# A change to a kernel

A Trainium2 kernel in raw Bass. Each change is traced through the code before it is run; then its result is given, and at the end why.

## The inputs

From the reference program:

~~~python
kernel_name = 'mk_adaln_d2_jaxref_r8_e0b873'
~~~

The reference program's inputs, by name, type and shape:

~~~text
L0_attn_x: float32 [2, 1024, 512]
L0_attn_wq_a: float32 [128, 512]
L0_attn_q_a_ln_w: float32 [128]
L0_attn_wq_b: float32 [4096, 128]
L0_attn_wkv_a: float32 [96, 512]
L0_attn_kv_a_ln_w: float32 [32]
L0_attn_wkv_b: float32 [6144, 32]
L0_attn_wo: float32 [512, 4096]
L0_ffn_W_base: float32 [512, 512]
L0_ffn_b_base: float32 [512]
L0_ffn_W_router: float32 [8, 512]
L0_ffn_b_router: float32 [8]
L0_ffn_lora_A: float32 [8, 512, 16]
L0_ffn_lora_B: float32 [8, 16, 512]
L0_c: float32 [2, 512]
L0_wmod: float32 [512, 3072]
L1_attn_wq: float32 [512, 512]
L1_attn_wk: float32 [512, 16]
L1_attn_wv: float32 [512, 16]
L1_attn_wo: float32 [512, 512]
L1_ffn_W_base: float32 [512, 512]
L1_ffn_b_base: float32 [512]
L1_ffn_enc0: float32 [32, 512]
L1_ffn_enc1: float32 [8, 512]
L1_ffn_coefs0: float32 [3, 512, 32]
L1_ffn_coefs1: float32 [3, 512, 8]
L1_ffn_mask0: bool [3, 512, 32]
L1_ffn_mask1: bool [3, 512, 8]
L1_c: float32 [2, 512]
L1_wmod: float32 [512, 3072]
~~~

## The kernel

This version passes the check below. Parts that the changes do not touch are left out, as marked.

~~~python
import math
from contextlib import ExitStack
import numpy as np
import concourse.bass as bass
from concourse import mybir
F32 = mybir.dt.float32
F32R = mybir.dt.float32r
BF16 = mybir.dt.bfloat16
U8 = mybir.dt.uint8
I32 = mybir.dt.int32
ALU = mybir.AluOpType
ACT = mybir.ActivationFunctionType
AX_X = mybir.AxisListType.X
P = 128
B, S, D = 2, 1024, 512
C = D // P
H = 32
NOPE, ROPE, VD, LAT = 64, 64, 128, 32
RH = ROPE // 2
QA = 128
HD = 16
G = 4
NG = H // G
TILES = S // P
HALF = 512
# ... lines 26 to 37 left out
def semaphores(ctx, nc, prefix, names):
    return {name: ctx.enter_context(nc.semaphore(prefix + name)) for name in names.split()}
# ... lines 40 to 43 left out
HALVES = 2
TH = TILES // HALVES
def clear(nc, *groups):
    with nc.Block() as block:
        @block.sync
        def _(sp):
            for sems in groups:
                for sem in sems.values():
                    sp.sem_clear(sem)
# ... lines 53 to 79 left out
def opening(nc, k, t, x_in, scratch, s):
    with ExitStack() as ctx:
        sb = lambda n, sh, d=F32: ctx.enter_context(nc.sbuf_tensor("op_" + n, sh, d))
# ... lines 83 to 89 left out
        hi, lo = sb("hi", [P, 2 * P]), sb("lo", [P, 2 * P])
# ... lines 91 to 95 left out
        W = QA + LAT + ROPE
        GH = B * HALVES
        wa, xt, h_t = sb("wa", [P, C, W]), sb("xt", [P, GH, TH, D]), sb("h_t", [P, TH, C, P])
# ... lines 99 to 112 left out
        slot = lambda *what: ring[stream[what] % WSLOTS]
# ... lines 114 to 146 left out
        with nc.Block() as block:
            @block.sync
            def _(sp):
# ... lines 150 to 199 left out
                sp.dma_start(scratch["wout0"].rearrange("g p n -> p g n"), vo[:]).then_inc(s["vo_out"], 16)
# ... lines 201 to 205 left out
                sp.dma_start(scratch["w_feed1"].rearrange("(k p) n -> p k n", p=P), wj).then_inc(s["wj_out"], 16)
# ... lines 207 to 326 left out
            def _(act):
# ... lines 328 to 330 left out
                def rows_out(l, i):
# ... lines 332 to 336 left out
                    nc.scalar.activation(rows[:, i, :], bank("rows", l, i)[:, 0:2 * P], ACT.Copy).then_inc(s["rows_out"], 1)
# ... lines 338 to 355 left out
                def query_out(g):
                    act.wait_ge(s["lat_t_psum"], g + 1)
                    nc.scalar.activation(k.qa_t[:, g // HALVES, HALF * (g % HALVES):HALF * (g % HALVES + 1)], tq[:], ACT.Copy).then_inc(s["qat_done"], 1)
                def joined_out(g):
                    act.wait_ge(s["vo_psum"], g + 1)
                    nc.scalar.activation(vo[:, g, :], bank("vo", g)[:], ACT.Copy).then_inc(s["vo_done"], 1)
# ... lines 362 to 393 left out
            def _(dve):
                def statistics(g):
                    dve.wait_ge(x_in_sem[g], 16)
                    for i in range(TH):
                        nc.vector.bn_stats(st[:, g, i, :], xt[:, g, i, :]).then_inc(s["stats_done"], 1)
# ... lines 399 to 401 left out
                def normalise(g):
                    dve.wait_ge(s["std_done"], g + 1)
                    nc.vector.reciprocal(sd[:, g, 1], sd[:, g, 0]).then_inc(s["rstd_done"], 1)
                    dve.wait_ge(s["rstd_done"], g + 1)
                    for i in range(TH):
                        nc.vector.tensor_scalar(xt[:, g, i, :], xt[:, g, i, :], mv[:, g, i, 0:1], sd[:, g, 1, i, :],
                                                ALU.subtract, ALU.mult).then_inc(s["xn_done"], 1)
# ... lines 409 to 413 left out
                def clamp(l):
# ... lines 415 to 417 left out
                    nc.vector.tensor_scalar(hi[:], g, 0.25, None, ALU.max).then_inc(s["gate_max"], 1)
                    nc.vector.tensor_scalar(lo[:], g, -0.25, None, ALU.min).then_inc(s["gate_min"], 1)
                    dve.wait_ge(s["gate_max"], l + 1)
                    nc.vector.scalar_tensor_tensor(out=hi[:], in0=g, scalar=0.0, in1=hi[:], op0=ALU.is_ge, op1=ALU.mult).then_inc(s["gate_pos"], 1)
                    dve.wait_ge(s["gate_min"], l + 1)
                    nc.vector.scalar_tensor_tensor(out=lo[:], in0=g, scalar=0.0, in1=lo[:], op0=ALU.is_lt, op1=ALU.mult).then_inc(s["gate_neg"], 1)
                    dve.wait_ge(s["gate_pos"], l + 1)
                    dve.wait_ge(s["gate_neg"], l + 1)
                    nc.vector.tensor_tensor(grow[:, l, :], hi[:], lo[:], ALU.add).then_inc(s["gate_done"], 1)
                def rms(g):
# ... lines 428 to 439 left out
                    for kind, width in enumerate((QA, LAT)):
                        nc.vector.tensor_scalar(rr[:, g, 0, kind], ss[:, g, kind], 1.0 / width, RMS_EPS, ALU.mult, ALU.add).then_inc(s["ms_done"], 1)
                    if g == 0:
                        dve.wait_ge(s["small_in"], 64)
                    dve.wait_ge(s["raw_done"], 2 * (g + 1))
                    x1, x2 = raw[:, h, :, X1:X1 + RH], raw[:, h, :, X2:X2 + RH]
                    cs, sn = cos_n[:, TH * h:TH * (h + 1), :], sin_n[:, TH * h:TH * (h + 1), :]
                    for m, (a, c) in enumerate(((x1, cs), (x2, sn), (x2, cs), (x1, sn))):
                        nc.vector.tensor_tensor(tm[:, h, m], a, c, ALU.mult).then_inc(s["ropes_done"], 1)
# ... lines 449 to 454 left out
                    nc.vector.reciprocal(rr[:, g, 2], rr[:, g, 1]).then_inc(s["rr_done"], 1)
                    dve.wait_ge(s["rr_done"], g + 1)
                    nc.vector.tensor_tensor(cr[:, h], raw[:, h, :, QA:QA + LAT], rr[:, g, 2, 1].to_broadcast([P, TH, LAT]), ALU.mult).then_inc(s["c_done"], 1)
                    nc.vector.tensor_tensor(qa[:, h], raw[:, h, :, 0:QA], rr[:, g, 2, 0].to_broadcast([P, TH, QA]), ALU.mult).then_inc(s["qa_done"], 1)
                    dve.wait_ge(s["c_done"], g + 1)
                    for dst in (kk[:, h, :, 0:LAT], k.cn[:, b, TH * h:TH * (h + 1), :]):
                        nc.vector.tensor_tensor(dst, cr[:, h], kv_ln[:].unsqueeze(1).to_broadcast([P, TH, LAT]), ALU.mult).then_inc(s["cn_done"], 1)
# ... lines 462 to 465 left out
                    dve.wait_ge(s["khi_done"], g + 1)
                    nc.vector.tensor_tensor(k.klo[0:KR, b, cols], tk[0:KR, :], k.khi[0:KR, b, cols].bitcast(F32), ALU.subtract).then_inc(s["klo_done"], 1)
                def ropes():
                    dve.wait_ge(s["rope_in"], 16)
                    nc.vector.tensor_scalar(wq[:, :, 1:3, :], wq[:, :, 1:3, :], lnw[:, 0:1], SCALE0, ALU.mult, ALU.mult).then_inc(s["rope_done"], 1)
                def scaled():
                    dve.wait_ge(s["lat_psum"], 1)
                    for c in range(2):
                        nc.vector.tensor_scalar(wq[:, 4 * c:4 * c + 4, 0, :], bank("lat", c)[:].rearrange("p (g n) -> p g n", n=P),
                                                lnw[:, 0:1], SCALE0, ALU.mult, ALU.mult).then_inc(s["lat_done"], 1)
                def masked():
                    dve.wait_ge(s["jf_in"], 48)
                    nc.vector.tensor_copy(mf[:].rearrange("p e c r -> p (e c r)"), mw[:].rearrange("p e c r -> p (e c r)").bitcast(U8)).then_inc(s["mask_done"], 1)
                    dve.wait_ge(s["mask_done"], 1)
                    nc.vector.tensor_tensor(mf[:], mf[:], co[:], ALU.mult).then_inc(s["w_done"], 1)
# ... lines 481 to 484 left out
                def updated():
                    arrived(dve, "base")
                    dve.wait_ge(s["lat_psum"], 1)
                    for c in range(C):
                        dve.wait_ge(s["d_psum"], c + 1)
                        nc.vector.scalar_tensor_tensor(out=wj[:, c, :], in0=bank("d", c)[:], scalar=ADAPT, in1=slot("base")[:, c, :],
                                                       op0=ALU.mult, op1=ALU.add).then_inc(s["d_done"], 1)
# ... lines 492 to 494 left out
                nc.vector.reciprocal(sg[:], ex[:]).then_inc(s["sigm"], 1)
                dve.wait_ge(s["sigm"], 1)
                dve.wait_ge(s["zero_set"], 1)
                for l in range(2):
                    nc.vector.tensor_tensor(silu[:, l, :, 0:B], cin[:, l], sg[:, l], ALU.mult).then_inc(s["silu_done"], 1)
                statistics(0)
                normalise(0)
# ... lines 502 to 509 stand in the diff
                statistics(3)
                keys(0)
                normalise(3)
# ... lines 513 to 527 left out
UNITS = G * (4 + 8)
QUADS = UNITS // G
STEPS0 = B * NG
# ... lines 531 to 538 left out
MID_AT = {3: 2, 5: 3, 7: 3, 9: 2, 11: 2}
# ... lines 540 to 545 left out
FIRST_UNIT = [sum(UNITS_OF[:n]) for n in range(QUADS)]
# ... lines 547 to 551 left out
def quad_work(t, n):
# ... lines 553 to 557 left out
    lo = UNITS - sum(own.values()) + sum(own.get(i, 0) for i in range(n))
    pieces += [("max", t, u) for u in range(lo, lo + own.get(n, 0))]
    if t + 1 < STEPS0:
        lo = sum(ahead.get(i, 0) for i in range(n))
# ... lines 562 to 578 left out
def attention0(nc, k, s, opened, o_dram, sums, recips, next_loads):
    with ExitStack() as ctx:
        sb = lambda n, sh, d=F32: ctx.enter_context(nc.sbuf_tensor("at_" + n, sh, d))
# ... lines 582 to 590 left out
        u_sb, d_sb, spread = sb("u_sb", [P, 2, S]), sb("d_sb", [P, S]), sb("spread", [P, S])
        den = sb("den", [P, G * S // P])
# ... lines 593 to 622 left out
        with nc.Block() as block:
            @block.sync
            def _(sp):
                def first_queries(hf):
                    cols = slice(HALF * hf, HALF * (hf + 1))
                    for blk in range(3):
                        if blk == 0:
                            sp.wait_ge(s["lat_hi"], hf + 1)
                        if blk == 1:
                            sp.wait_ge(s["qhi_done"], 2 * hf + 2)
                        for j in range(G):
                            sp.dma_start(words(qhi[0][LAT * blk:LAT * (blk + 1), hf, j, :]), words(shi[LAT * j:LAT * (j + 1), blk, cols])
                                         ).then_inc(q_in[0] if hf else s["q_first"], 16)
                def queries(t):
# ... lines 637 to 649 left out
                def results(t):
                    sp.wait_ge(s["u_copied"], 4 * t + 4)
                    sp.dma_start(sums[t], d_sb[0:P:LAT, :]).then_inc(s["sum_out"], 16)
                    sp.wait_ge(s["sum_out"], 16 * (t + 1))
                    sp.dma_start(den[:], sums[t].rearrange("j (c e) -> (j c) e", e=G * S // P)).then_inc(s["sum_in"], 16)
                    sp.wait_ge(s["recip_done"], t + 1)
                    sp.dma_start(recips[t].rearrange("j (c e) -> (j c) e", e=G * S // P), den[:]).then_inc(s["recip_out"], 16)
                    sp.wait_ge(s["recip_out"], 16 * (t + 1))
                    if t >= 1:
                        sp.wait_ge(s["out_done"], t)
                    for j in range(G):
                        sp.dma_start(spread[LAT * j:LAT * (j + 1), :], recips[t][j:j + 1, :].to_broadcast([LAT, S])).then_inc(s["recip_in"], 16)
                def outcome(t):
                    sp.wait_ge(s["out_done"], t + 1)
                    sp.dma_start(o_dram[t], u_sb[:, t % 2, :]).then_inc(s["o_out"], 16)
# ... lines 665 to 683 left out
            def _(pool):
# ... lines 685 to 712 left out
                def normalise(t):
                    pool.wait_ge(s["recip_in"], 16 * G * (t + 1))
                    nc.gpsimd.tensor_tensor(u_sb[:, t % 2, :], u_sb[:, t % 2, :], spread[:], ALU.mult).then_inc(s["out_done"], 1)
# ... lines 716 to 742 left out
            def _(act):
                def copy_out(t, hf):
                    act.wait_ge(s["pv_done"], t * QUADS + (12 if hf else 4))
                    if hf == 0 and t >= 1:
                        act.wait_ge(s["sum_out"], 16 * t)
                    if hf == 0 and t >= 2:
                        act.wait_ge(s["o_out"], 16 * (t - 1))
                    nc.scalar.activation(d_sb[:, HALF * hf:HALF * (hf + 1)], dp[:], ACT.Copy).then_inc(s["u_copied"], 1)
                    nc.scalar.activation(u_sb[:, t % 2, HALF * hf:HALF * (hf + 1)], op[:], ACT.Copy).then_inc(s["u_copied"], 1)
                def maxima_out(t, half):
# ... lines 753 to 755 left out
                    nc.scalar.activation(mrow[:, half, :], bank("turn", t, half)[0:G * TILES // 2, 0:P], ACT.Copy, scale=-1.0).then_inc(s["mrow_done"], 1)
                    act.wait_ge(s["mrow_done"], 2 * t + half + 1)
                    act.dma_start(words(qhi[t % 2][MR:MR + 1, half, :, :]), words(mrow[:, half, :])).then_inc(row_in[half][t % 2], 16)
                def queries_hi(t, hf):
                    tm = terms(2 * t + hf)
                    act.wait_ge(s["rot_done"], 2 * (2 * t + hf) + 2)
                    if t >= 1:
                        moved(act, q_in, t - 1)
                    for r in range(2):
                        nc.scalar.activation(shi[:, 1 + r, HALF * hf:HALF * (hf + 1)], tm[:, r, :], ACT.Copy).then_inc(s["qhi_done"], 1)
                def exps(t, n):
                    c0 = columns(n) if UNITS_OF[n] == G else 0
                    for i in range(UNITS_OF[n]):
                        x = t * SCORES + FIRST_UNIT[n] + i
                        if x >= RING0:
                            before = x - RING0
                            held = max(m for m in range(QUADS) if FIRST_UNIT[m] <= before % SCORES)
                            act.wait_ge(s["pv_done"], before // SCORES * QUADS + held + 1)
# ... lines 774 to 793 left out
            def _(dve):
# ... lines 795 to 816 left out
                def projected(t, u):
                    hf, part = u // 3, u % 3
# ... lines 819 to 835 left out
                def reciprocal(t):
                    dve.wait_ge(s["sum_in"], 16 * (t + 1))
                    nc.vector.reciprocal(den[:], den[:]).then_inc(s["recip_done"], 1)
# ... lines 839 to 854 left out
            def _(pe):
# ... lines 856 to 915 left out
                def project_q(t, u):
                    hf, part = u // 3, u % 3
                    freed(pe, "queries", t, u)
                    nc.tensor.matmul(bank("queries", t, u)[:], k.wq[:, t % NG, part, :], k.qa_t[:, t // NG, HALF * hf:HALF * (hf + 1)],
                                     start=True, stop=True).then_inc(s["pj_ready"], 1)
# ... lines 921 to 926 left out
                for g in range(STEPS0 * QUADS):
# ... lines 928 to 936 left out
                    between = max(len(pieces) - MID_AT.get(n, 0), 0)
# ... lines 938 to 958 left out
RG = 64
MAXROW = 3 * HD
STEPS1 = B * NG
# ... lines 962 to 973 left out
ATT1 = ("q_in2 q_in3 m_in0 m_in1 m_in2 m_in3 sc_ready exp_done pv_done u_copied mx_ready mx_done mx_joined "
        "mt_ready mrow_done u_moved sum_out sum_in recip_done recip_out recip_in att_done w_hi w_lo")
ALL = B * TILES
GH = B * HALVES
OSLOTS, XSLOTS, HSLOTS = 6, 6, 6
# ... lines 979 to 1004 left out
AHEAD = "wo_in0 wo_in1 o_in0 o_in1 o_in2 o_in3"
NEXT_QUERIES = "q_in0 q_in1"
def projection(k):
    return k.early[:].rearrange("p (g n) -> p g n", g=NG)
def outcomes(k):
# ... lines 1010 to 1015 left out
MID = ("w_in qw_in gates_in0 gates_in1 x_in0 x_in1 o_in4 o_in5 x_out0 x_out1 x_out2 x_out3 x_out4 x_out5 "
# ... lines 1017 to 1020 left out
def middle(nc, k, t, x_in, x_mid, o_dram, q_dram, s, stale, queries_in):
    with ExitStack() as ctx:
        sb = lambda n, sh, d=F32: ctx.enter_context(nc.sbuf_tensor("ml_" + n, sh, d))
# ... lines 1024 to 1031 left out
        xt, x1, xn = sb("xt", [P, 2, TH, D]), sb("x1", [P, XSLOTS, D]), sb("xn", [P, 2, D])
# ... lines 1033 to 1036 left out
        x2, xn2, h2_t = sb("x2", [P, XSLOTS, D]), sb("xn2", [P, 2, D]), sb("h2_t", [P, 2, TH, C, P])
# ... lines 1038 to 1061 left out
        with nc.Block() as block:
            @block.sync
            def _(sp):
# ... lines 1065 to 1124 left out
                for i in range(XSLOTS):
                    sp.wait_ge(x_out[i], 16 * len(range(i, ALL, XSLOTS)))
                for m in range(C):
                    sp.wait_ge(q_out[m], 16 * 2 * GH)
                for i in range(2):
                    sp.wait_ge(keys_in[i], 16 * 6 * GH // 2)
            @block.gpsimd
            def _(pool):
                pool.memset(k.vn[:, :, :, HD:2 * HD], 1.0).then_inc(s["filled"], 1)
                for sem in stale.values():
                    pool.sem_clear(sem)
            @block.tensor
            def _(pe):
# ... lines 1138 to 1190 left out
                def queries(g, m):
# ... lines 1192 to 1223 left out
            def _(act):
# ... lines 1225 to 1235 left out
                def low_out(g):
                    act.wait_ge(s["lt_psum"], g + 1)
                    past(act, s["f_psum"], TH * (g - 1))
                    nc.scalar.activation(low_t[:, g % 2].rearrange("p i n -> p (i n)"), bank("lt", g, 0)[:], ACT.Copy).then_inc(s["lt_done"], 1)
# ... lines 1240 to 1247 left out
                def query_hi(g, m):
# ... lines 1249 to 1251 left out
                    nc.scalar.activation(q_hi[:, m, :], bank("q", g, m)[:], ACT.Copy, scale=SCALE1).then_inc(s["qhi_done"], 1)
# ... lines 1253 to 1268 left out
            def _(dve):
                def first(n):
# ... lines 1271 to 1276 left out
                    nc.vector.tensor_tensor(x1[:, slot, :], yps[:], gates[:, b, 0, :], ALU.mult).then_inc(s["gated"], 1)
# ... lines 1278 to 1280 left out
                    nc.vector.tensor_tensor(x1[:, slot, :], x1[:, slot, :], xt[:, g % 2, i, :], ALU.add).then_inc(s["x1_done"], 1)
                    dve.wait_ge(s["x1_done"], n + 1)
                    nc.vector.bn_stats(st[:, 0, n, :], x1[:, slot, :]).then_inc(s["stats_done"], 1)
# ... lines 1284 to 1286 left out
                    nc.vector.reciprocal(sd[:, 0, 1, n, :], sd[:, 0, 0, n, :]).then_inc(s["rstd_done"], 1)
                    dve.wait_ge(s["rstd_done"], n + 1)
                    past(dve, s["h_psum"], n - 1)
                    nc.vector.tensor_scalar(xn[:, n % 2, :], x1[:, slot, :], mv[:, 0, n, 0:1], sd[:, 0, 1, n, :],
                                            ALU.subtract, ALU.mult).then_inc(s["xn_done"], 1)
                def second(n):
# ... lines 1293 to 1296 left out
                    nc.vector.tensor_tensor(x2[:, slot, :], fps[:], bias[:], ALU.add).then_inc(s["biased"], 1)
                    dve.wait_ge(s["biased"], n + 1)
                    nc.vector.tensor_tensor(x2[:, slot, :], x2[:, slot, :], gates[:, b, 1, :], ALU.mult).then_inc(s["gated2"], 1)
                    dve.wait_ge(s["gated2"], n + 1)
                    nc.vector.tensor_tensor(x2[:, slot, :], x2[:, slot, :], x1[:, slot, :], ALU.add).then_inc(s["x2_done"], 1)
                    dve.wait_ge(s["x2_done"], n + 1)
                    nc.vector.bn_stats(st[:, 1, n, :], x2[:, slot, :]).then_inc(s["stats2_done"], 1)
# ... lines 1304 to 1306 left out
                    nc.vector.reciprocal(sd[:, 1, 1, n, :], sd[:, 1, 0, n, :]).then_inc(s["rstd2_done"], 1)
                    dve.wait_ge(s["rstd2_done"], n + 1)
                    past(dve, s["h2_psum"], n - 1)
                    nc.vector.tensor_scalar(xn2[:, n % 2, :], x2[:, slot, :], mv[:, 1, n, 0:1], sd[:, 1, 1, n, :],
                                            ALU.subtract, ALU.mult).then_inc(s["xn2_done"], 1)
                def experts(g):
# ... lines 1313 to 1316 left out
                    nc.vector.tensor_tensor(z, lps[:, :, P:P + E], rbias[:].unsqueeze(1).to_broadcast([P, TH, E]), ALU.add).then_inc(s["z_done"], 1)
# ... lines 1318 to 1323 left out
                    nc.vector.tensor_tensor(kz, zs, count, ALU.mult).then_inc(s["kz_done"], 1)
# ... lines 1325 to 1330 left out
                    nc.vector.reciprocal(rk, kn).then_inc(s["rk_done"], 1)
                    nc.vector.tensor_tensor(eq, count, kn.to_broadcast([P, TH, E]), ALU.is_equal).then_inc(s["eq_done"], 1)
                    dve.wait_ge(s["eq_done"], g + 1)
                    nc.vector.tensor_tensor(sel, eq, cum, ALU.mult).then_inc(s["sel_done"], 1)
# ... lines 1335 to 1338 left out
                    nc.vector.scalar_tensor_tensor(out=tau, in0=ts, scalar=-1.0, in1=rk, op0=ALU.add, op1=ALU.mult).then_inc(s["tau_done"], 1)
                    dve.wait_ge(s["tau_done"], g + 1)
                    nc.vector.tensor_tensor(zt, z, tau.to_broadcast([P, TH, E]), ALU.subtract).then_inc(s["zt_done"], 1)
# ... lines 1342 to 1345 left out
                    nc.vector.tensor_tensor(low[:, g % 2].rearrange("p t (e r) -> p t e r", r=R), lps[:, :, 0:P].rearrange("p t (e r) -> p t e r", r=R),
                                            ew.unsqueeze(3).to_broadcast([P, TH, E, R]), ALU.mult).then_inc(s["lw_done"], 1)
                def keys_values(g):
                    b, h = divmod(g, HALVES)
                    both = bank("kv", g, 0)[:, 0:TH * 2 * HD].rearrange("p (i e) -> p i e", i=TH)
                    dve.wait_ge(s["kv_psum"], g + 1)
                    nc.vector.tensor_copy(kv[:, g], both[:, :, 0:HD]).then_inc(s["kv_done"], 1)
                    nc.vector.tensor_copy(k.vn[:, b, TH * h:TH * (h + 1), 0:HD], both[:, :, HD:2 * HD]).then_inc(s["v_done"], 1)
                def query_lo(g, m):
                    dve.wait_ge(s["qhi_done"], C * g + m + 1)
                    nc.vector.scalar_tensor_tensor(out=q_lo[:, m, :], in0=bank("q", g, m)[:], scalar=SCALE1, in1=q_hi[:, m, :].bitcast(F32),
                                                   op0=ALU.mult, op1=ALU.subtract).then_inc(s["qlo_done"], 1)
                def split_keys(g):
                    dve.wait_ge(s["kt_psum"], g + 1)
                    past(dve, keys_in[g % 2], 16 * 6 * (g // 2))
                    nc.vector.tensor_copy(k_hi[:, g % 2, :], bank("kt", g, 0)[0:HD, :]).then_inc(s["khi_done"], 1)
                    dve.wait_ge(s["khi_done"], g + 1)
                    nc.vector.tensor_tensor(k_lo[:, g % 2, :], bank("kt", g, 0)[0:HD, :], k_hi[:, g % 2, :].bitcast(F32), ALU.subtract).then_inc(s["klo_done"], 1)
# ... lines 1364 to 1382 left out
def max_banks():
    order = [("max", u) for u in range(LEAD)] + [("turn", 0)]
    for q in range(QSETS):
        if q % QUADS == TURN_AT and q // QUADS + 1 < STEPS1:
# ... lines 1387 to 1403 stand in the diff
        q_in, m_in = [s[f"q_in{i}"] for i in range(SLOTS1)], [s[f"m_in{i}"] for i in range(SLOTS1)]
        MOVES = 16 * 3 * 2
        banks = max_banks()
# ... lines 1407 to 1412 left out
        with nc.Block() as block:
            @block.sync
            def _(sp):
                def move(t):
                    move_queries(sp, q[t % SLOTS1], q_dram, t, q_in[t % SLOTS1])
                def maxima_row(t):
                    sp.wait_ge(s["mrow_done"], t + 1)
# ... lines 1420 to 1442 stand in the diff
                for t in range(STEPS1):
                    if t >= 1:
# ... lines 1445 to 1459 stand in the diff
                    qc, kt = QK[n]
                    c0 = max(kt - 4 * qc, 0) * P
                    cols = slice(c0, HALF) if UNITS1_OF[n] == G else slice(0, PAIRS * (HALF - c0))
                    for i in range(UNITS1_OF[n]):
                        x = t * SCORES1 + FIRST1[n] + i
                        if x >= RING1:
                            held = max(m for m in range(QUADS) if FIRST1[m] <= (x - RING1) % SCORES1)
                            act.wait_ge(s["pv_done"], (x - RING1) // SCORES1 * QUADS + held + 1)
                        act.wait_ge(s["sc_ready"], x + 1)
                        nc.scalar.activation(prob[:, x % RING1, cols], scp[x % BANKS1][:, cols], ACT.Exp).then_inc(s["exp_done"], 1)
                def copy_out(t, hf):
                    act.wait_ge(s["pv_done"], t * QUADS + (12 if hf else 4))
# ... lines 1472 to 1478 stand in the diff
                        act.wait_ge(m_in[(t - 2) % SLOTS1], 32 * ((t - 2) // SLOTS1 + 1))
                    nc.scalar.activation(mrow[:, t % 2, :], mxp[banks["turn", t][0]][0:G * TILES, 0, 0:P], ACT.Copy, scale=-1.0).then_inc(s["mrow_done"], 1)
                maxima_out(0)
                for t in range(STEPS1):
                    for n in range(QUADS):
                        if n == TURN_AT and t + 1 < STEPS1:
# ... lines 1485 to 1489 left out
                            copy_out(t, 0)
                copy_out(STEPS1 - 1, 1)
            @block.gpsimd
# ... lines 1493 to 1506 stand in the diff
                    t, (i, qt, part) = u // MSTEP, MPAIRS[u % MSTEP]
                    if u % MSTEP == 0 and t >= 2:
                        dve.wait_ge(s["mt_ready"], t - 1)
# ... lines 1510 to 1513 left out
                    else:
                        nc.vector.reduce_max(mxd[:, t % 2, :, i, qt:qt + 1], tile[:, :, 0:(qt % 4 + 1) * P], AX_X).then_inc(s["mx_done"], 1)
                    if u % MSTEP == MSTEP - 1:
# ... lines 1517 to 1527 stand in the diff
                    if i == 0:
                        dve.wait_ge(closed["wo_in"], 16)
                    if i == C:
                        dve.wait_ge(closed["w_in"], 32)
                    nc.vector.tensor_copy(high[:, c, :], whole[:, c, :]).then_inc(s["w_hi"], 1)
                    dve.wait_ge(s["w_hi"], i + 1)
                    nc.vector.tensor_tensor(low[:, c, :], whole[:, c, :], high[:, c, :].bitcast(F32), ALU.subtract).then_inc(s["w_lo"], 1)
                for u in range(LEAD):
                    maximum(u)
                for g in range(QSETS):
# ... lines 1538 to 1547 stand in the diff
                def score(t, n, j):
                    qc, kt = QK[n]
                    x = t * SCORES1 + FIRST1[n] + j
# ... lines 1551 to 1553 left out
                    rows, group = slice(RG * jj, RG * jj + MAXROW + 1), slice(RG * jj, RG * (jj + 1))
                    if both:
                        out = scp[x % BANKS1][:, 0:PAIRS * w].rearrange("p (i c) -> p i c", i=PAIRS)
                        queries = q[t % SLOTS1][rows, :, HALF * qc + c0:HALF * (qc + 1)]
                        block = out[:, :, 0:P]
                        after = lambda part: k.tri[group, 2 + part, :].unsqueeze(1).to_broadcast([RG, PAIRS, P])
                    else:
                        s0 = min(c0, HALF - 2 * P)
                        out = scp[x % BANKS1][:, s0:HALF]
                        queries = q[t % SLOTS1][rows, j // 2, HALF * qc + s0:HALF * (qc + 1)]
# ... lines 1564 to 1568 left out
                    mm = nc.tensor.matmul(out, k.keys[rows, t // NG, kt * P:(kt + 1) * P], queries, start=True, stop=not diagonal)
# ... lines 1570 to 1573 left out
                def maximum(u):
# ... lines 1575 to 1582 left out
                    for jj in range(2):
                        rows = slice(RG * jj, RG * jj + MAXROW)
                        mm = nc.tensor.matmul(tile[:, jj, 0:max(w, 2 * P)], q[t % SLOTS1][rows, i, qt * P:(qt + 1) * P],
                                              k.keys[rows, t // NG, k0:k0 + max(w, 2 * P)], start=True, stop=full)
# ... lines 1587 to 1597 left out
                def turn_maxima(t):
                    pe.wait_ge(s["mx_joined"], t + 1)
                    freed(pe, ("turn", t))
                    nc.tensor.transpose(mxp[banks["turn", t][0]][0:G * TILES, 0, 0:P], mxd[:, t % 2].rearrange("p j i q -> p (j i q)"),
                                        k.ident[:]).then_inc(s["mt_ready"], 1)
                def values(t, n):
# ... lines 1604 to 1607 left out
                    if kt == 0 and 2 * t + qc > 0:
                        pe.wait_ge(s["u_copied"], 2 * t + qc)
                    for j in range(G):
                        p0 = c0 if UNITS1_OF[n] == G else j // 2 * (HALF - c0)
                        mm = nc.tensor.matmul(op[2 * HD * j:2 * HD * (j + 1), c0:HALF], k.vn[:, t // NG, kt, :],
# ... lines 1613 to 1618 left out
                for g in range(QSETS):
                    t, n = divmod(g, QUADS)
                    if n == TURN_AT and t + 1 < STEPS1:
# ... lines 1622 to 1624 left out
                    mine = range(LEAD + MQUAD * g, min(LEAD + MQUAD * (g + 1), MSTEP * STEPS1))
                    for i in range(MQUAD):
                        for u in mine[i:i + 1]:
                            maximum(u)
                        if t == STEPS1 - 1:
                            if n == 0 and i == 0:
                                pe.wait_ge(s["mx_done"], MSTEP * STEPS1)
                                pe.wait_ge(s["mrow_done"], STEPS1)
                            unread(t)
                        for j in range(2 * i, min(2 * i + 2, UNITS1_OF[n])):
                            score(t, n, j)
                    if g % 2 and g >= 3:
                        values(*divmod(g - 3, QUADS))
# ... lines 1638 to 1644 stand in the diff
def closing_loads(sp, k, t, w_dram, s):
    sp.dma_start(k.wo1, t["wo1"].rearrange("(k p) n -> p k n", p=P)).then_inc(s["wo_in"], 16)
    sp.dma_start(k.wf1, w_dram.rearrange("(k p) n -> p k n", p=P)).then_inc(s["w_in"], 16)
    sp.dma_start(k.bias1[:], t["b_base1"]).then_inc(s["w_in"], 16)
# ... lines 1649 to 1660 stand in the diff
        st, mv, sd = sb("st", [P, ALL, 6]), sb("mv", [P, ALL, 2]), sb("sd", [P, 2, ALL, 1])
        yps, fps, hps = ps("yps", [P, 2, D]), ps("fps", [P, 2, D]), ps("hps", [P, 2, C, P])
        with nc.Block() as block:
            @block.sync
# ... lines 1665 to 1670 stand in the diff
                for i in range(XSLOTS):
                    sp.wait_ge(x_out[i], 16 * len(range(i, ALL, XSLOTS)))
            @block.tensor
            def _(pe):
                def project(n):
# ... lines 1676 to 1680 left out
                    pe.wait_ge(s["alo_done"], n + 1)
# ... lines 1682 to 1684 left out
                def turn(n):
                    pe.wait_ge(s["xn_done"], n + 1)
                    past(pe, s["h_done"], C * (n - 1))
                    for c in range(C):
                        tr = nc.tensor.transpose(hps[:, n % 2, c, :], xn[:, n % 2, c * P:(c + 1) * P], k.ident[:])
                    tr.then_inc(s["h_psum"], 1)
                def feed(n):
# ... lines 1692 to 1696 left out
                    pe.wait_ge(s["lo_done"], n + 1)
# ... lines 1698 to 1708 left out
            def _(act):
# ... lines 1710 to 1712 left out
                def modulate(n):
                    b = n // TILES
                    act.wait_ge(s["h_psum"], n + 1)
                    past(act, s["lo_done"], n - 1)
                    for c in range(C):
                        nc.scalar.activation(h_t[:, n % 2, c, :], hps[:, n % 2, c, :], ACT.Identity, bias=k.mods[1][:, 2, c, b:b + 1],
                                             scale=k.mods[1][:, 3, c, b:b + 1]).then_inc(s["h_done"], 1)
                    act.wait_ge(s["h_done"], C * (n + 1))
# ... lines 1721 to 1726 stand in the diff
                for slot in range(LAST):
                    if slot + 1 < ALL:
                        outcome(slot + 1)
# ... lines 1730 to 1734 left out
            def _(pool):
                def outcome(n):
                    pool.wait_ge(s["ahi_done"], n + 1)
                    past(pool, s["y_psum"], n + 1 - ASLOTS)
                    nc.gpsimd.tensor_tensor(a_lo[:, n % ASLOTS], att(n), a_hi[:, n % ASLOTS].bitcast(F32), ALU.subtract).then_inc(s["alo_done"], 1)
                def normed(n):
                    pool.wait_ge(s["hi_done"], n + 1)
                    past(pool, s["f_psum"], n - 1)
# ... lines 1743 to 1748 stand in the diff
                        normed(slot - 2)
            @block.vector
            def _(dve):
                def first(n):
                    b, g, slot = n // TILES, n // TH, n % XSLOTS
# ... lines 1754 to 1756 left out
                    past(dve, s["x2_done"], n + 1 - XSLOTS)
                    nc.vector.tensor_tensor(x1[:, slot, :], yps[:, n % 2, :], k.gates1[:, b, 0, :], ALU.mult).then_inc(s["gated"], 1)
# ... lines 1759 to 1761 left out
                    nc.vector.tensor_tensor(x1[:, slot, :], x1[:, slot, :], xt[:, g, n % TH, :], ALU.add).then_inc(s["x1_done"], 1)
                    dve.wait_ge(s["x1_done"], n + 1)
                    nc.vector.bn_stats(st[:, n, :], x1[:, slot, :]).then_inc(s["stats_done"], 1)
                    dve.wait_ge(s["stats_done"], n + 1)
                    nc.vector.bn_aggr(mv[:, n, :], st[:, n, :]).then_inc(s["meanvar_done"], 1)
                def normalise(n):
                    dve.wait_ge(s["std_done"], n + 1)
                    nc.vector.reciprocal(sd[:, 1, n, :], sd[:, 0, n, :]).then_inc(s["rstd_done"], 1)
                    dve.wait_ge(s["rstd_done"], n + 1)
                    past(dve, s["h_psum"], n - 1)
                    nc.vector.tensor_scalar(xn[:, n % 2, :], x1[:, n % XSLOTS, :], mv[:, n, 0:1], sd[:, 1, n, :],
                                            ALU.subtract, ALU.mult).then_inc(s["xn_done"], 1)
                def second(n):
                    b, slot = n // TILES, n % XSLOTS
                    dve.wait_ge(s["f_psum"], n + 1)
                    past(dve, x_out[slot], 16 * (n // XSLOTS))
                    nc.vector.tensor_tensor(x2[:, slot, :], fps[:, n % 2, :], k.bias1[:], ALU.add).then_inc(s["biased"], 1)
                    dve.wait_ge(s["biased"], n + 1)
# ... lines 1780 to 1785 stand in the diff
                    if 0 <= slot - FEED1 - 1 < ALL:
                        second(slot - FEED1 - 1)
                    if slot < ALL:
                        normalise(slot)
class Kept:
    pass
def constants(nc, k, t):
    with ExitStack() as ctx:
        s = semaphores(ctx, nc, "co_", "filled ident_done causal_done after_done rounded")
        after = ctx.enter_context(nc.sbuf_tensor("co_after", [P, 2 * P], F32))
# ... lines 1796 to 1819 left out
        clear(nc, s)
def layers(nc, k, t, x_in, out, scratch):
    with ExitStack() as ctx:
        sb = lambda n, sh, d=F32: ctx.enter_context(nc.sbuf_tensor("l1_" + n, sh, d))
        dram = lambda n, sh: nc.dram_tensor("l_" + n, sh, F32, kind="Internal").ap()
        o_dram = dram("o", (STEPS0, P, S))
        k.early, early = held_buffer(nc, ctx, "early")
        k.late, late = held_buffer(nc, ctx, "late")
        k.early_q, k.late_q = early([P, HALVES, G, HALF]), late([P, HALVES, G, HALF])
        ahead, queries_in = semaphores(ctx, nc, "hd_", AHEAD), semaphores(ctx, nc, "t1_", NEXT_QUERIES)
        held = ctx.enter_context(ExitStack())
        attended = semaphores(held, nc, "t0_", ATT0)
        with ExitStack() as inner:
            si = lambda n, sh, d=F32: inner.enter_context(nc.sbuf_tensor("l0_" + n, sh, d))
            k.qa_t = si("qa_t", [QA, B, S])
            k.khi, k.klo = si("khi", [KR + 1, B, S], F32R), si("klo", [KR, B, S], F32R)
            k.cn = si("cn", [P, B, TILES, LAT])
            k.cos_t, k.sin_t = si("cos_t", [P, S]), si("sin_t", [P, S])
            k.wq = si("wq", [QA, NG, 3, P])
            opened = semaphores(inner, nc, "op_", OPEN)
            opening(nc, k, t, x_in, scratch, opened)
            attention0(nc, k, attended, opened, o_dram, dram("sums0", (STEPS0, G, S)), dram("recips0", (STEPS0, G, S)),
                       lambda sp: middle_loads(sp, k, o_dram, scratch["wout0"], ahead))
        k.vn = sb("vn", [P, B, TILES, 2 * HD])
        k.keys = sb("keys", [P, B, S], F32R)
        k.tri = sb("tri", [P, 6, P], BF16)
        queries = (scratch["queries1"], dram("queries_b", (2, C, P, S)))
        between = {**semaphores(ctx, nc, "ml_", MID), **ahead}
        middle(nc, k, t, x_in, scratch["x_mid"], o_dram, queries, between, attended, queries_in)
        held.close()
        k.att_t = sb("att_t", [P, B, C, S])
        k.wo1_hi, k.wo1_lo, k.wf1_hi, k.wf1_lo = [sb(n, [P, C, D], F32R) for n in ("wo1_hi", "wo1_lo", "wf1_hi", "wf1_lo")]
# ... lines 1852 to 1861 stand in the diff
        sb = lambda n, sh, d=F32: ctx.enter_context(nc.sbuf_tensor(n, sh, d))
        k = Kept()
        k.ident, k.causal, k.ones = sb("ident", [P, P]), sb("causal", [P, HALF]), sb("ones", [P, LAT])
# ... lines 1865 to 1867 left out
        k.gate_rows = [nc.dram_tensor(f"gate_rows{l}", (B, 2, D), F32, kind="Internal").ap() for l in range(2)]
        constants(nc, k, t)
        layers(nc, k, t, t["x"], out, scratch)
def rope_tables():
# ... lines 1872 to 1874 left out
    hi = high + 0.001 if low == high else float(high)
    ramp = np.clip((np.arange(RH, dtype=np.float32) - low) / (hi - low), 0.0, 1.0)
# ... lines 1877 to 1879 left out
    f = np.outer(np.arange(S, dtype=np.float32), inv)
    return np.cos(f).astype(np.float32), np.sin(f).astype(np.float32)
def fourier():
    n = D
# ... lines 1884 to 1887 left out
def lay_out(i):
# ... lines 1889 to 1895 left out
    pe = wqb[:, NOPE:].reshape(NG, G, RH, 2, QA)
    o = {
        "x": a["L0_attn_x"].reshape(B * S, D),
# ... lines 1899 to 1919 left out
SCRATCH = {"wq0": (NG, QA, 3 * P), "wout0": (NG, P, D), "x_mid": (B * S, D), "w_feed1": (D, D), "queries1": (2, C, P, S)}
def kernel(**inputs):
# ... lines 1922 to 1926 left out
    scratch = {n: nc.dram_tensor(f"scratch_{n}", shape, F32, kind="Internal").ap() for n, shape in SCRATCH.items()}
# ... lines 1928 to 1931 left out
~~~

## The check

Each version is built for the chip and then run in the instruction-level simulator with its race detector on. The run must end, and the outputs must be finite and agree with the reference within bounds. A version can fail by a data race, a semaphore race, a deadlock, NaN or inf, wrong values, a read of memory that it has not written, or a refusal by the build. The simulator fills memory that was never written with NaN and refuses most reads of bytes that still belong to an earlier tile. The race detector takes semaphore waits and drains, with what follows from them, as order. Queue order serves between TensorE's matmuls and transposes, except in the row-tile case below; on another engine it does not order a compute instruction's write after an earlier compute instruction's read, whatever the distance. It also counts as data races, when nothing orders them, two engines on one PSUM bank and 32-partition quadrant, reads included; two matmuls from different row tiles of one tiling mode into one bank and quadrant; and two Pool instructions in which different Q7 cores both read or both write the same 16 partitions, the cores being counted from each operand's start partition. A wait on an engine's compute instruction covers its earlier compute instructions. Most reads of SBUF or PSUM bytes last written under another tensor's name are refused, padding included.

## Change 1, to the kernel above

~~~diff
--- before.py
+++ after.py
@@ -502,8 +502,8 @@
                 columns(0, 0)
                 statistics(1)
                 normalise(1)
+                scaled()
                 rms(0)
-                scaled()
                 statistics(2)
                 normalise(2)
                 rms(1)
@@ -1387,17 +1387,49 @@
             order.append(("turn", q // QUADS + 1))
         order += [("max", u) for u in range(LEAD + MQUAD * q, min(LEAD + MQUAD * (q + 1), MSTEP * STEPS1))]
     return {what: (i % MXBANKS, order[i - MXBANKS] if i >= MXBANKS else None) for i, what in enumerate(order)}
-def attention1(nc, k, q_dram, sums, recips, stale, queries_in, next_loads, closed):
+class Outcomes:
+    def __init__(self, nc, k, s, sums, recips):
+        self.nc, self.k, self.s, self.sums, self.recips = nc, k, s, sums, recips
+    def results(self, sp, t):
+        k, s = self.k, self.s
+        sp.wait_ge(s["u_copied"], 2 * t + 2)
+        for j in range(G):
+            r = RG * (t % 2) + HD * j
+            sp.dma_start(k.att_t[r:r + HD, t // NG, t % NG // 2, :], k.u1[2 * HD * j:2 * HD * j + HD, t % 2, :]).then_inc(s["u_moved"], 16)
+        sp.dma_start(self.sums[t], k.u1[HD:P:2 * HD, t % 2, :]).then_inc(s["sum_out"], 16)
+        sp.wait_ge(s["sum_out"], 16 * (t + 1))
+        sp.dma_start(k.den1[:, t % 2, :], self.sums[t].rearrange("j (c e) -> (j c) e", e=G * S // P)).then_inc(s["sum_in"], 16)
+    def reciprocal(self, dve, t):
+        k, s = self.k, self.s
+        dve.wait_ge(s["sum_in"], 16 * (t + 1))
+        if t >= 2:
+            dve.wait_ge(s["recip_out"], 16 * (t - 1))
+        self.nc.vector.reciprocal(k.rec1[:, t % 2, :], k.den1[:, t % 2, :]).then_inc(s["recip_done"], 1)
+    def reciprocals(self, sp, t):
+        k, s = self.k, self.s
+        sp.wait_ge(s["recip_done"], t + 1)
+        sp.dma_start(self.recips[t].rearrange("j (c e) -> (j c) e", e=G * S // P), k.rec1[:, t % 2, :]).then_inc(s["recip_out"], 16)
+        sp.wait_ge(s["recip_out"], 16 * (t + 1))
+        if t >= 2:
+            sp.wait_ge(s["att_done"], t - 1)
+        for j in range(G):
+            r = RG * (t % 2) + HD * j
+            sp.dma_start(k.spread1[r:r + HD, :], self.recips[t][j:j + 1, :].to_broadcast([HD, S])).then_inc(s["recip_in"], 16)
+    def normalise(self, pool, t):
+        k, s = self.k, self.s
+        h = RG * (t % 2)
+        a = k.att_t[h:h + RG, t // NG, t % NG // 2, :]
+        pool.wait_ge(s["u_moved"], 16 * G * (t + 1))
+        pool.wait_ge(s["recip_in"], 16 * G * (t + 1))
+        self.nc.gpsimd.tensor_tensor(a, a, k.spread1[h:h + RG, :], ALU.mult).then_inc(s["att_done"], 1)
+def attention1(nc, k, q_dram, s, outcomes, stale, next_loads, closed):
     with ExitStack() as ctx:
         sb = lambda n, sh, d=F32: ctx.enter_context(nc.sbuf_tensor("as_" + n, sh, d))
         ps = lambda n, sh: ctx.enter_context(nc.psum_tensor("as_" + n, sh, F32))
-        s = {**semaphores(ctx, nc, "t1_", ATT1), **queries_in}
         q = first_queries1(k) + [sb(f"q{i}", [P, PAIRS, S], F32R) for i in range(2, SLOTS1)]
         prob = sb("prob", [P, RING1, HALF])
         mxd, mxf = sb("mxd", [P, 2, 2, PAIRS, TILES]), sb("mxf", [P, 2, 2, PAIRS, TILES // 2])
         mrow = sb("mrow", [G * TILES, 2, P], F32R)
-        u_sb = sb("u_sb", [P, 2, S])
-        den, rec, spread = sb("den", [P, 2, G * S // P]), sb("rec", [P, 2, G * S // P]), sb("spread", [P, S])
         scp = [ps(f"scp{i}", [P, HALF]) for i in range(BANKS1)]
         mxp = [ps(f"mxp{i}", [P, 2, HALF]) for i in range(MXBANKS)]
         op = ps("op", [P, HALF])
@@ -1420,23 +1452,6 @@
                     for jj in range(2):
                         sp.dma_start(words(q[t % SLOTS1][RG * jj + MAXROW:RG * jj + MAXROW + 1, :, :]),
                                      words(mrow[jj * G * TILES // 2:(jj + 1) * G * TILES // 2, t % 2, :])).then_inc(m_in[t % SLOTS1], 16)
-                def results(t):
-                    sp.wait_ge(s["u_copied"], 2 * t + 2)
-                    for j in range(G):
-                        r = RG * (t % 2) + HD * j
-                        sp.dma_start(k.att_t[r:r + HD, t // NG, t % NG // 2, :], u_sb[2 * HD * j:2 * HD * j + HD, t % 2, :]).then_inc(s["u_moved"], 16)
-                    sp.dma_start(sums[t], u_sb[HD:P:2 * HD, t % 2, :]).then_inc(s["sum_out"], 16)
-                    sp.wait_ge(s["sum_out"], 16 * (t + 1))
-                    sp.dma_start(den[:, t % 2, :], sums[t].rearrange("j (c e) -> (j c) e", e=G * S // P)).then_inc(s["sum_in"], 16)
-                def reciprocals(t):
-                    sp.wait_ge(s["recip_done"], t + 1)
-                    sp.dma_start(recips[t].rearrange("j (c e) -> (j c) e", e=G * S // P), rec[:, t % 2, :]).then_inc(s["recip_out"], 16)
-                    sp.wait_ge(s["recip_out"], 16 * (t + 1))
-                    if t >= 2:
-                        sp.wait_ge(s["att_done"], t - 1)
-                    for j in range(G):
-                        r = RG * (t % 2) + HD * j
-                        sp.dma_start(spread[r:r + HD, :], recips[t][j:j + 1, :].to_broadcast([HD, S])).then_inc(s["recip_in"], 16)
                 move(2)
                 next_loads(sp)
                 maxima_row(0)
@@ -1445,15 +1460,13 @@
                         if t + 3 < STEPS1:
                             sp.wait_ge(s["sc_ready"], SCORES1 * t)
                             move(t + 3)
-                        results(t - 1)
+                        outcomes.results(sp, t - 1)
                     elif t + 3 < STEPS1:
                         move(t + 3)
                     if t + 1 < STEPS1:
                         maxima_row(t + 1)
                     if t >= 1:
-                        reciprocals(t - 1)
-                results(STEPS1 - 1)
-                reciprocals(STEPS1 - 1)
+                        outcomes.reciprocals(sp, t - 1)
             @block.scalar
             def _(act):
                 def exps(t, n):
@@ -1472,7 +1485,7 @@
                     if t >= 2:
                         act.wait_ge(s["u_moved"], 16 * G * (t - 1))
                         act.wait_ge(s["sum_out"], 16 * (t - 1))
-                    nc.scalar.activation(u_sb[:, t % 2, HALF * hf:HALF * (hf + 1)], op[:], ACT.Copy).then_inc(s["u_copied"], 1)
+                    nc.scalar.activation(k.u1[:, t % 2, HALF * hf:HALF * (hf + 1)], op[:], ACT.Copy).then_inc(s["u_copied"], 1)
                 def maxima_out(t):
                     act.wait_ge(s["mt_ready"], t + 1)
                     if t >= 2:
@@ -1493,14 +1506,8 @@
             def _(pool):
                 for sem in stale.values():
                     pool.sem_clear(sem)
-                def normalise(t):
-                    h = RG * (t % 2)
-                    a = k.att_t[h:h + RG, t // NG, t % NG // 2, :]
-                    pool.wait_ge(s["u_moved"], 16 * G * (t + 1))
-                    pool.wait_ge(s["recip_in"], 16 * G * (t + 1))
-                    nc.gpsimd.tensor_tensor(a, a, spread[h:h + RG, :], ALU.mult).then_inc(s["att_done"], 1)
-                for t in range(STEPS1):
-                    normalise(t)
+                for t in range(STEPS1 - 1):
+                    outcomes.normalise(pool, t)
             @block.vector
             def _(dve):
                 def maximum(u):
@@ -1517,11 +1524,6 @@
                         late = mxd[:, t % 2, :, :, TILES // 2:TILES]
                         dve.wait_ge(s["mx_done"], u + 1)
                         nc.vector.tensor_tensor(late, late, mxf[:, t % 2], ALU.max).then_inc(s["mx_joined"], 1)
-                def reciprocal(t):
-                    dve.wait_ge(s["sum_in"], 16 * (t + 1))
-                    if t >= 2:
-                        dve.wait_ge(s["recip_out"], 16 * (t - 1))
-                    nc.vector.reciprocal(rec[:, t % 2, :], den[:, t % 2, :]).then_inc(s["recip_done"], 1)
                 def split_weights(i):
                     which, c = divmod(i, C)
                     whole, high, low = (k.wo1, k.wo1_hi, k.wo1_lo) if which == 0 else (k.wf1, k.wf1_hi, k.wf1_lo)
@@ -1538,10 +1540,9 @@
                     for u in range(LEAD + MQUAD * g, min(LEAD + MQUAD * (g + 1), MSTEP * STEPS1)):
                         maximum(u)
                     if g % QUADS == 8 and g >= QUADS:
-                        reciprocal(g // QUADS - 1)
+                        outcomes.reciprocal(dve, g // QUADS - 1)
                     if g % QUADS == 2 and g // QUADS in range(2, 2 + 2 * C):
                         split_weights(g // QUADS - 2)
-                reciprocal(STEPS1 - 1)
                 dve.wait_ge(s["w_lo"], 2 * C)
             @block.tensor
             def _(pe):
@@ -1638,7 +1639,6 @@
                         values(*divmod(g - 2, QUADS))
                 for g in (QSETS - 2, QSETS - 1):
                     values(*divmod(g, QUADS))
-        clear(nc, s)
 FEED1, LAST, ASLOTS = 4, ALL + 4, 3
 CLOSE = ("wo_in w_in gates_in x_in0 x_in1 x_in2 x_in3 x_out0 x_out1 x_out2 x_out3 x_out4 x_out5 "
          "y_psum gated x1_done stats_done meanvar_done std_done rstd_done xn_done h_psum h_done hi_done lo_done ahi_done alo_done f_psum biased gated2 x2_done")
@@ -1649,12 +1649,12 @@
     for b in range(B):
         for a in range(2):
             sp.dma_start(k.gates1[:, b, a, :], k.gate_rows[1][b][a:a + 1, :].to_broadcast([P, D])).then_inc(s["gates_in"], 16)
-def closing(nc, k, x_in, x_out_dram, s):
+def closing(nc, k, x_in, x_out_dram, s, outcomes):
     with ExitStack() as ctx:
         sb = lambda n, sh, d=F32: ctx.enter_context(nc.sbuf_tensor("fg_" + n, sh, d))
         ps = lambda n, sh: ctx.enter_context(nc.psum_tensor("fg_" + n, sh, F32))
         x_in_sem, x_out = [s[f"x_in{i}"] for i in range(GH)], [s[f"x_out{i}"] for i in range(XSLOTS)]
-        xt, x1, xn, x2 = sb("xt", [P, GH, TH, D]), sb("x1", [P, XSLOTS, D]), sb("xn", [P, 2, D]), sb("x2", [P, XSLOTS, D])
+        xt, x1, xn, x2 = sb("xt", [P, GH, TH, D]), sb("x1", [P, XSLOTS, D]), *[k.late[:, lo:hi].rearrange("p (n d) -> p n d", d=D) for lo, hi in ((0, 2 * D), (2 * D, (2 + XSLOTS) * D))]
         h_t, h_hi, h_lo = sb("h_t", [P, 2, C, P]), sb("h_hi", [P, 2, C, P], F32R), sb("h_lo", [P, 2, C, P], F32R)
         a_hi, a_lo = sb("a_hi", [P, ASLOTS, C, P], F32R), sb("a_lo", [P, ASLOTS, C, P], F32R)
         att = lambda n: k.att_t[:, n // TILES, :, n % TILES * P:(n % TILES + 1) * P]
@@ -1665,6 +1665,9 @@
             def _(sp):
                 for g in range(GH):
                     sp.dma_start(xt[:, g], x_in[HALF * g:HALF * (g + 1), :].rearrange("(n p) d -> p n d", p=P)).then_inc(x_in_sem[g], 16)
+                    if g == 0:
+                        outcomes.results(sp, STEPS1 - 1)
+                        outcomes.reciprocals(sp, STEPS1 - 1)
                 for n in range(ALL):
                     sp.wait_ge(s["x2_done"], n + 1)
                     sp.dma_start(x_out_dram[n * P:(n + 1) * P, :], x2[:, n % XSLOTS, :]).then_inc(x_out[n % XSLOTS], 16)
@@ -1721,6 +1724,8 @@
                     past(act, s["f_psum"], n - 1)
                     nc.scalar.activation(h_hi[:, n % 2], h_t[:, n % 2], ACT.Copy).then_inc(s["hi_done"], 1)
                 def outcome(n):
+                    if n == TILES:
+                        act.wait_ge(outcomes.s["att_done"], STEPS1)
                     past(act, s["y_psum"], n + 1 - ASLOTS)
                     nc.scalar.activation(a_hi[:, n % ASLOTS], att(n), ACT.Copy).then_inc(s["ahi_done"], 1)
                 outcome(0)
@@ -1743,6 +1748,8 @@
                     nc.gpsimd.tensor_tensor(h_lo[:, n % 2], h_t[:, n % 2], h_hi[:, n % 2].bitcast(F32), ALU.subtract).then_inc(s["lo_done"], 1)
                 outcome(0)
                 for slot in range(LAST):
+                    if slot == 3:
+                        outcomes.normalise(pool, STEPS1 - 1)
                     if slot + 1 < ALL:
                         outcome(slot + 1)
                     if 0 <= slot - 2 < ALL:
@@ -1780,6 +1787,7 @@
                     nc.vector.tensor_tensor(x2[:, slot, :], x2[:, slot, :], k.gates1[:, b, 1, :], ALU.mult).then_inc(s["gated2"], 1)
                     dve.wait_ge(s["gated2"], n + 1)
                     nc.vector.tensor_tensor(x2[:, slot, :], x2[:, slot, :], x1[:, slot, :], ALU.add).then_inc(s["x2_done"], 1)
+                outcomes.reciprocal(dve, STEPS1 - 1)
                 for slot in range(LAST + 1):
                     if slot < ALL:
                         first(slot)
@@ -1852,10 +1860,14 @@
         k.wo1, k.wf1 = [k.late[:, C * D * i:C * D * (i + 1)].rearrange("p (c n) -> p c n", c=C) for i in range(2)]
         k.bias1, k.gates1 = sb("bias1", [P, D]), sb("gates1", [P, B, 2, D])
         closed = semaphores(ctx, nc, "fg_", CLOSE)
-        attention1(nc, k, queries, dram("sums1", (STEPS1, G, S)), dram("recips1", (STEPS1, G, S)), between, queries_in,
+        k.u1, k.spread1 = sb("u1", [P, 2, S]), sb("spread1", [P, S])
+        k.den1, k.rec1 = sb("den1", [P, 2, G * S // P]), sb("rec1", [P, 2, G * S // P])
+        attended1 = {**semaphores(ctx, nc, "t1_", ATT1), **queries_in}
+        outcomes = Outcomes(nc, k, attended1, dram("sums1", (STEPS1, G, S)), dram("recips1", (STEPS1, G, S)))
+        attention1(nc, k, queries, attended1, outcomes, between,
                    lambda sp: closing_loads(sp, k, t, scratch["w_feed1"], closed), closed)
-        closing(nc, k, scratch["x_mid"], out, closed)
-        clear(nc, closed)
+        closing(nc, k, scratch["x_mid"], out, closed, outcomes)
+        clear(nc, closed, attended1)
 def build(nc, t, out, scratch):
     nc.disable_value_cache = True
     with ExitStack() as ctx:
~~~

### Trace

1. The diff, hunk by hunk.
- Opening, vector: `scaled()` moves ahead of `rms(0)`; touches `wq`, `lat_psum`, `lat_done`.
- New class `Outcomes`: `results`, `reciprocal`, `reciprocals`, `normalise` on `k.u1`, `k.den1`, `k.rec1`, `k.spread1`, `k.att_t`.
- `attention1`: buffers and semaphores come from outside; sync, scalar, pool and vector use `outcomes`; step `STEPS1 - 1` is dropped from the tail; `clear(nc, s)` goes.
- `closing`: `xn` and `x2` become views of `k.late`; sync runs the last `results`/`reciprocals` after `x_in` load 0; vector runs the last `reciprocal` first; pool runs the last `normalise` at slot 3; scalar waits `att_done` at `n == TILES`.
- `layers`: allocates the four buffers and `attended1`, and clears `closed` and `attended1` at the end.

2. Opening. `scaled()` waits `s["lat_psum"]` for 1, then writes `wq[:, 4c:4c+4, 0, :]`. Could the tensor engine need something from `rms(0)` before it produces "lat"? The tensor stream and the bank rotation are left out, so the deciding lines are unseen. The printed operands of `scaled` (`lnw`, the "lat" banks, `wq`) are none that `rms(0)` is shown writing. No fault can be stated here.

3. Sizes. `STEPS1 = B * NG` = 16, `QUADS` = 12, `TILES` = 8, `ALL` = 16. The split-off step is t = 15: `t // NG` = 1, `t % NG // 2` = 3, `RG * (t % 2)` = 64. It touches `att_t[64:128, 1, 3, :]`.

4. Are the earlier steps still complete inside `attention1`? At sync t = 15, `results(14)` and `reciprocals(14)` run. Vector runs `reciprocal(14)` at g = 188 (188 % 12 = 8, 188 // 12 = 15). Pool runs t = 0..14, so `att_done` reaches 15. `recip_in` for 14 is met by `pool.wait_ge(s["recip_in"], 16 * G * (t + 1))`, 960. Steps 0 to 14 close.

5. Last step, sync. `results(15)` waits `u_copied` 32, given by `copy_out(STEPS1 - 1, 1)` on scalar. Its moves bring `u_moved` to 1024. `sum_out` is awaited at 256, then `den1[:, 1]` is loaded; its earlier reader, `reciprocal(13)`, is covered since sync already waited `recip_done` 15. `reciprocals(15)` waits `recip_done` 16, from vector's first call in `closing`, which needs only `sum_in` 256 and `recip_out` 224. Then `recip_out` 256 and `att_done` 14, already 15. The `spread1[64:128]` rewrite is therefore after `normalise(13)`. No cycle: vector's `first(0)` comes after the reciprocal, and sync issued `x_in` load 0 beforehand.

6. Does anything read `att_t[64:128, 1, 3]` early? `att(n)` for n = 0..7 takes index 0 in the batch dimension. Scalar `outcome(8)` has `act.wait_ge(outcomes.s["att_done"], STEPS1)`; pool `outcome(8)` follows through `ahi_done` 9. Pool needs slots 0 to 3 only for `normalise(15)`, and those depend on tiles 0 to 3, so scalar's wait cannot starve it. The data dependency is held by that line.

7. `k.late` views. The weight views are columns 0:2048 and 2048:4096. `xn` takes 0:1024 and `x2` 1024:4096, so (2 + 6) * 512 = 4096 fits. The readers of the weights are `split_weights` on vector, the last at g // 12 = 9, followed by `dve.wait_ge(s["w_lo"], 2 * C)`; `closing` uses the split copies. The writes of `xn` and `x2` are on the same engine after that wait, and every `xn` or `x2` byte is written under `k.late` before its read. The final stores are awaited through `x_out`.

8. Space. `closing` loses 4 KiB + 12 KiB and carries 8 KiB + 4 KiB + 256 B + 256 B, which is smaller. `attention1` holds the same bytes as before. The ATT1, CLOSE and MID semaphores were already live together in `attention1`, so the count does not grow.

9. Clearing. The waits gone with `clear(nc, s)` are none; the counters now have to run on, and they do: 15 → 16 for `att_done`, 960 → 1024 for `u_moved`. Each last DMA increment is awaited by sync or by pool's `normalise(15)`, before the closing clear.

10. New neighbours on Pool. `normalise(15)` is `tensor_tensor(a, a, k.spread1[64:128, :])` on 64 partitions starting at 64. Under the check's rule the cores are counted from the operand's start partition: cores 0 to 3 serve partitions 64–79, 80–95, 96–111 and 112–127. The other Pool work of `closing`, `outcome(n)` and `normed(n)`, spans 128 partitions from 0, so cores 4 to 7 serve those same groups. Inside `attention1` all `normalise` calls used start 0 or start 64 with 64 partitions: each 16-partition group was always served by one core, so no clash existed there. The clash is new.

11. Does a wait separate them? In slot 2 Pool issues `outcome(3)`, which writes `a_lo[:, 0]`, and `normed(0)`, which writes `h_lo[:, 0]`. In slot 3 comes `normalise(15)`, whose waits are `u_moved` 1024 and `recip_in` 1024. Those come from sync DMAs, which depended on `u_copied`, `sum_out`, vector's `recip_done`, `recip_out` and `att_done` 14. None of these follows from `outcome(3)` or `normed(0)`. So partitions 64–79 are read and written by core 4 in `normed(0)` and by core 0 in `normalise(15)` with no order.

12. After it, `outcome(4)` waits `ahi_done` 5 and `past(..., s["y_psum"], 2)`. Those follow from scalar and from tensor work on tiles 0 to 2, which needs `alo_done` 3 at most. Nothing there waits `att_done` 16; the only such wait is at `n == TILES`. `normalise(15)` is thus unordered with `outcome(4)` too. The Trainium skill's GPSIMD engine reference says consecutive Pool instructions are no barrier between the Q7 cores, so queue order does not close this. The bytes differ, but the check's rule speaks of the 16 partitions that both read or both write.

13. Weighing. Sizes, semaphore totals, the `k.late` overlay and the `att_done` handover hold on the printed lines. The unseen tensor order behind the moved `scaled()` is a remaining doubt. The one fault found is on every schedule: the 64-partition `normalise(STEPS1 - 1)` sits among 128-partition Pool instructions with no wait between. The forecast is a data race between Pool instructions in `closing`.

Verdict before the run: it fails with a data race (chance of passing: 27 in 100).

### Result

The version failed with a data race.

~~~text
RaceCondition: Single-core race (core 0)
READ(op_lnw) without proper synchronization with prior op WRITE(op_lnw) that updates op_small_in to 64, but this READ only waited on op_small_in >= 0. The prior op is SDMA packets on HWDGE queue of SP (qSPDynamicHW) engines 0,1,2,3,4,5,6,7,8,9,10,11,12,13,14,15 (#14 on engine 0).
Prior Instruction I-134 :  SP DMACopy out=[dt.float32@op_lnw_set:[[1, 128], [1, 1]]] in=[dt.float32@in_q_ln_set:[[1, 128], [1, 1]]] queue=qSPDynamicHW mode=Copy oob_is_err=True cce_op=AluOpType.bypass single_packet=False ant_dge_precooked=True  update:S[op_small_in]+=16
Current Instruction I-1023 : DVE TensorScalarPtr wait:S[op_lat_psum]>=1 out=[dt.float32@l0_wq_set:[[3072, 128], [384, 4], [1, 128]]] in=[dt.float32@op_wps0_set:[[512, 128], [1, 512]], dt.float32@op_lnw_set:[[1, 128], [1, 1]], 0.19496949473302969] op0=AluOpType.mult reverse0=False op1=AluOpType.mult reverse1=False apply_transpose=False is_tensor_scalar_addr=False is_scalar_tensor_tensor=False is_tensor_tensor_scan=False negate_second_output=False  update:S[op_lat_done]++1
~~~

## Trying a fix

The message: the vector instruction in `scaled` reads `lnw` having waited only for `op_lat_psum` 1, while the SP load of `lnw` raises `op_small_in` to 64. The only printed vector wait for 64 is in `rms`, under `if g == 0`. Change 1 put `scaled()` ahead of `rms(0)`, hence ahead of that wait. `scaled` must wait for `small_in` itself; undoing the move would lose the change's order. `ropes` also reads `lnw`, but its call likely follows `rms(0)`, since lines 502 to 512 hold none. The run stopped before `closing`. Steps 10 to 12 hold there: `normalise(15)` has different Q7 cores on partitions 64 to 127 than its neighbours. It needs `lo_done` 1 before it, covering slots 0 to 2, and `att_done` 16 after it.

~~~diff
--- before.py
+++ after.py
@@ -470,4 +470,5 @@
                     nc.vector.tensor_scalar(wq[:, :, 1:3, :], wq[:, :, 1:3, :], lnw[:, 0:1], SCALE0, ALU.mult, ALU.mult).then_inc(s["rope_done"], 1)
                 def scaled():
+                    dve.wait_ge(s["small_in"], 64)
                     dve.wait_ge(s["lat_psum"], 1)
                     for c in range(2):
@@ -1750,5 +1751,7 @@
                 for slot in range(LAST):
                     if slot == 3:
+                        pool.wait_ge(s["lo_done"], 1)
                         outcomes.normalise(pool, STEPS1 - 1)
+                        pool.wait_ge(outcomes.s["att_done"], STEPS1)
                     if slot + 1 < ALL:
                         outcome(slot + 1)
~~~

The full count of `small_in` now precedes the first read of `lnw`, and its load is issued early on SP. In `closing` the two waits put `normalise(15)` after every earlier Pool instruction and before `outcome(4)`. Neither can starve: `normed(0)` is already issued, and `normalise(15)` depends on sync and the first vector call. No buffer or semaphore is added. The left-out tensor order and the `late` overlay remain the risk. Chance of passing: 84 in 100.

The patched version passed the check.

The run confirms that the patched version passes, on the simulator and not on a chip. With `small_in` awaited at 64, the patch cures the race on `lnw`. The passing run shows no Pool race with the Pool hunk in place, but no run was made without it, so its need rests on the core rule and not on a run; it gives up the overlap of `normalise(15)` with its Pool neighbours. The wait in `rms` is now redundant on the vector engine. That `ropes()` is called after `rms(0)` rests on left-out lines.

## Why change 1 failed

The deciding rule is the one that the Trainium skill's DMA page gives: data has landed only once the completion semaphore has its full increment. `lat_psum` 1 is not shown to follow from that count. In the passing kernel `rms(0)` ran first on the same engine, and its once-only wait covered `scaled()` as well.

A chip could be harmed: if the small load is late, `wq` is scaled by stale bytes. How often that happens is not run.

The trace in hindsight. The outcome was forecast from another cause: steps 10 to 13 rest on Pool cores in `closing`, while the message names `op_lnw` in the opening. Step 2 is false in "No fault can be stated here". It asked what `rms(0)` writes, not which waits it holds, and `dve.wait_ge(s["small_in"], 64)` was printed. Two smaller slips decide nothing: step 1 has scalar use `outcomes` in `attention1`, where it only takes `k.u1`; and step 9 has each last DMA increment awaited by sync or Pool, while `sum_in` 256 is awaited by vector, in `reciprocal(15)`, on whose `recip_done` 16 sync then waits. The load of `lnw` itself was left out, as was the tensor order that step 13 doubted; the message settles that `lat_psum` gave no order after the load. The Pool clash follows from the printed lines and the core rule, but no run showed it: the first stopped earlier, and the patched version has waits on both sides of `normalise(15)`. The recounted values 960, 1024, 256 and 224 hold.

To carry over. When a call is moved ahead of another on the same engine, list the waits inside the call it overtakes, above all a once-only one such as `if g == 0`, and check that each operand of the moved call still has its load awaited.
